# A change to a kernel

A Trainium2 kernel in raw Bass. Each change is traced through the code before it is run; then its result is given, and at the end why.

## The inputs

The reference program's inputs, by name, type and shape:

~~~text
x: float32 [128, 64, 128]
ctx_1024: float32 [128, 64, 128]
mask_1x1xSxS2_ik0: int32 [1, 1, 64, 64]
L0_attn_W_in: float32 [128, 512]
L0_attn_conv_w: float32 [4, 1, 256]
L0_attn_conv_b: float32 [256]
L0_attn_W_x: float32 [256, 96]
L0_attn_W_dt: float32 [64, 256]
L0_attn_b_dt: float32 [256]
L0_attn_A_log: float32 [256, 16]
L0_attn_D: float32 [256]
L0_attn_W_out: float32 [256, 128]
L0_xattn_Wq: float32 [128, 128]
L0_xattn_bq: float32 [128]
L0_xattn_Wk: float32 [128, 128]
L0_xattn_bk: float32 [128]
L0_xattn_Wv: float32 [128, 128]
L0_xattn_bv: float32 [128]
L0_xattn_Wo: float32 [128, 128]
L0_xattn_bo: float32 [128]
L0_ffn_weight: float32 [128, 128]
L0_ffn_aux_weight1: float32 [128, 128]
L0_ffn_aux_weight2: float32 [128, 128]
L0_ffn_bias: float32 [128]
~~~

## The kernel

This version passes the check below. Parts that the changes do not touch are left out, as marked.

~~~python
import numpy as np
import concourse.bass as bass
from concourse import mybir
from contextlib import ExitStack
def decoder_layer(nc, t, out_dram):
    F32, BF16, I32 = mybir.dt.float32, mybir.dt.bfloat16, mybir.dt.int32
    ALU, ACT, AX = mybir.AluOpType, mybir.ActivationFunctionType, mybir.AxisListType
    B, S, D = t["x"].shape
    P = 128
    NB = 8
    R = NB * S
    G = B // NB
    NP = R // P
    CH = t["L0_attn_W_out"].shape[0]
    NH2 = CH // P
    NS = t["L0_attn_A_log"].shape[1]
    KC = t["L0_attn_conv_w"].shape[0]
    DTR = t["L0_attn_W_dt"].shape[0]
    SSP = DTR + 2 * NS
    H = 16
    HD = D // H
    HP = H // 2
    NU = 2 * NP
    SP_ = KC - 1 + S
    VW = HD + 1
    EPS = 1e-5
    NEG = -1.0e30
    QSCALE = float(HD) ** -0.5
    N4, C32 = 4, 32
    NQ = NS // N4
    NG = CH // C32
    STEPS = NQ * NG // 2
    HALF = STEPS // NH2
    def step_of(n):
        half, q, pair = n // HALF, n % HALF // 2, n % 2
        return half, q, half * (NG // NH2) + 2 * pair
    POOL_C = (0, 1, 4, 5, 8, 9, 13)
    def by_pool(n):
        return n in POOL_C
    def products(n, pool):
        return sum(by_pool(i) == pool for i in range(n))
    POOL_STEPS = products(STEPS, True)
    DVE_STEPS = STEPS - POOL_STEPS
    C_PAIRS = [p for p in range(STEPS // 2) if not (by_pool(2 * p) and by_pool(2 * p + 1))]
    assert R == 512 and NH2 == 2 and NP == 4 and SSP == 96 and NS == 16 and STEPS == 16 and G % 2 == 0
    DA_BANK, C_BANK, Y_BANK = 0, 2, 3
    NST = 3
    NDB = 3
    PIECES = [
        [("y1", 3, "T"), ("conv1-", 4, "A")],
        [("outp", 7, "T"), ("pt6", 5, "U"), ("pt7", 6, "U")],
        [("conv1", 4, "A")],
        [("pv3", 6, "U"), ("gate0", 5, "S"), ("x1tr", 7, "T")],
        [("ssp", 4, "A"), ("atr", 7, "U"), ("gate1", 6, "S")],
        [("wo", 7, "U"), ("qT", 5, "T"), ("dt0", 4, "A")],
        [("sc0", 5, "T"), ("dt1", 7, "A")],
        [("v", 4, "T")],
        [("y0", 3, "S"), ("pt0", 5, "T"), ("pt1", 6, "T"), ("x2tr", 7, "U")],
        [("ctr", 4, "S"), ("sc2-", 5, "T")],
        [("pv0", 4, "T"), ("ffn", 7, "U"), ("sc2", 5, "T")],
        [("pt2", 5, "T"), ("pt3", 6, "T")],
        [("xtr", 7, "B"), ("kT", 4, "S"), ("sc4-", 5, "T")],
        [("pv1", 4, "T"), ("sc4", 5, "T"), ("conv0-", 7, "B")],
        [("pt4", 5, "T"), ("pt5", 6, "T"), ("conv0", 7, "B")],
        [("sc6", 5, "T"), ("pv2", 4, "T")]]
    TAIL = [
        [("y1", 3, "T"), ("outp", 7, "T"), ("pt6", 0, "U"), ("pt7", 1, "U"), ("pv3", 4, "U"), ("v", 2, "T"),
         ("x1tr", 3, "T"), ("atr", 0, "U"), ("qT", 7, "T"), ("wo", 4, "U"), ("sc0", 5, "T"), ("sc2", 0, "T"),
         ("sc4", 2, "T"), ("pt0", 7, "T"), ("pt1", 4, "T"), ("sc6", 5, "T"), ("x2tr", 4, "U"), ("pv0", 7, "T"),
         ("pt2", 0, "T"), ("pt3", 1, "T"), ("ffn", 4, "U"), ("pv1", 7, "T"), ("pt4", 2, "T"), ("pt5", 3, "T"),
         ("pv2", 7, "T")],
        [("pt6", 0, "U"), ("pt7", 1, "U"), ("pv3", 4, "U"), ("atr", 2, "U"), ("wo", 7, "U"), ("x2tr", 3, "U"),
         ("ffn", 5, "U")]]
    JOBS = [piece for slot in PIECES for piece in slot if piece[0][-1] != "-"]
    PE_SUBS = (1, 2,)
    def states(k, n):
        return (k * (STEPS // 2) + n // 2) % NST * 2 + n % 2
    def kinds(k):
        return "".join(c for c, first in (("B", -2), ("A", -1), ("S", 0), ("T", 1), ("U", 2), ("V", 3)) if first <= k < first + G)
    def jobs(k, bank=None):
        return [j for j in (JOBS if k < G else TAIL[k - G] if k < G + 2 else []) if j[2] in kinds(k) and bank in (None, j[1])]
    def before(k, bank=None):
        return sum(len(jobs(i, bank)) for i in range(-2, k))
    def bank_of(name, k):
        return next(j[1] for j in jobs(k) if j[0] == name)
    def on_pe(i, k):
        return k < G and i in PE_SUBS
    def pairs(i, k, pe):
        return sum(on_pe(j % NP, j // NP + 1) == pe for j in range((k - 1) * NP + i + 1))
    def ready(name, k):
        return before(k) + [j[0] for j in jobs(k)].index(name) + 1
    def read(name, k):
        bank = bank_of(name, k)
        return before(k, bank) + [j[0] for j in jobs(k, bank)].index(name) + 1
    def read_before(name, bank, k):
        order = [j[0] for j in jobs(k)]
        return before(k, bank) + sum(j[1] == bank for j in jobs(k)[:order.index(name)])
    def added(eng, k, pair):
        if pair == 7:
            eng.wait_ge(work_ready, ready("y1", k + 1))
        elif pair == 3:
            eng.wait_ge(work_ready, ready("y0", k))
        else:
            eng.wait_ge(y_added, k * 6 + (pair if pair > 3 else pair + 1))
    def wait(eng, semaphore, value):
        if value > 0:
            eng.wait_ge(semaphore, value)
    ctx = ExitStack()
    with ctx:
        def sb(name, shape, dt=F32):
            return ctx.enter_context(nc.sbuf_tensor(name, shape, dt))
        def sem(name):
            return ctx.enter_context(nc.semaphore(name))
# ... lines 114 to 142 left out
        v_bd = sb("v_bd", [P, NB, HP, 2 * VW])
# ... lines 144 to 165 left out
        x1T = sb("x1T", [P, R])
        qT = sb("qT", [P, R])
        nmax = sb("nmax", [P, 2, H])
        pr = sb("pr", [P, 2, 2, R])
# ... lines 170 to 174 left out
        attT = sb("attT", [P, R])
# ... lines 176 to 178 left out
        ps = ctx.enter_context(nc.psum_tensor("ps", [P, 8, 512], F32))
        da = ps[:, DA_BANK:DA_BANK + 2, :]
        bc_rows = nc.dram_tensor("bc_rows", [2, 2 * NS, R], F32, kind="Internal").ap()
        dt_rows = nc.dram_tensor("dt_rows", [2, NH2, P, R], F32, kind="Internal").ap()
        u_rows = nc.dram_tensor("u_rows", [2, NH2, P, R], F32, kind="Internal").ap()
# ... lines 184 to 196 left out
        work_ready = sem("work_ready")
# ... lines 198 to 222 left out
        def over_groups(eng, iteration):
            for k in range(-2, G + 3):
                iteration(k, k % 2)
        block = ctx.enter_context(nc.Block())
        @block.sync
        def _(sp):
# ... lines 229 to 259 left out
            def spread_states(dst, first, group, loaded):
                for i in range(N4):
                    sp.dma_start(dst[i * C32:(i + 1) * C32, :],
                                 bc_rows[group % 2, first + i:first + i + 1, :].to_broadcast([C32, R])
                                 ).then_inc(loaded, 16)
            def spread_channels(dst, rows, group, half, loaded, blocks=slice(0, N4)):
                src = rows[group % 2, half].rearrange("(j c) r -> c j r", c=C32)[:, blocks, :]
                for i in range(N4):
                    sp.dma_start(dst[i * C32:(i + 1) * C32, half * N4 + blocks.start:half * N4 + blocks.stop, :],
                                 src).then_inc(loaded, 16)
            def load_c(q, group):
                if group > 0:
                    wait(sp, cs_pool, (group - 1) * POOL_STEPS + products(2 * (q + NQ) + 2, True))
                    wait(sp, c_ready, (group - 1) * len(C_PAIRS) + sum(p <= q + NQ for p in C_PAIRS))
                spread_states(c_rep[:, q, :], NS + N4 * q, group, c_loaded[q])
            def load_keys(first):
                for hh in range(first, first + 4):
                    sp.dma_start(k_bd[hh * HD:(hh + 1) * HD, :, hh % HP, :],
                                 kT[hh * HD:(hh + 1) * HD, :, :]).then_inc(kbd_loaded, 16)
            for k in range(-2, G + 3):
# ... lines 280 to 290 left out
                if "T" in kk:
                    sp.wait_ge(bank_read[bank_of("kT", k - 1)], read("kT", k - 1))
                    if "U" in kk:
                        sp.wait_ge(work_ready, ready("sc6", k - 1))
                    else:
                        sp.wait_ge(pool_const, POOL_CONSTS)
                    for first in range(0, H, 4):
                        load_keys(first)
                if "S" in kk:
# ... lines 300 to 304 left out
                    if "T" in kk:
                        sp.wait_ge(bank_read[bank_of("outp", k)], read("outp", k))
                    sp.dma_start(x_res[:, :, :], x_rows[k]).then_inc(xres_loaded, 16)
                if "A" in kk:
# ... lines 309 to 361 left out
        def _(pe):
# ... lines 363 to 379 left out
            def iteration(k, par):
                kk = kinds(k)
                nxt = 1 - par
                def job(name):
                    wait(pe, bank_read[bank_of(name, k)], read(name, k) - 1)
                    return ps[:, bank_of(name, k), :]
                def wait_read(name):
                    pe.wait_ge(bank_read[bank_of(name, k)], read(name, k))
                def transposes(bank, src):
                    for i in range(NP):
                        last = nc.tensor.transpose(bank[:, i * P:(i + 1) * P], src[:, i, :], ident[:, :])
                    last.then_inc(work_ready, 1)
                def rows_times(bank, lhsT, weights, bias, residual=None):
                    mm(bank, ones_b[:, 0:P], brows[:, bias:bias + D].unsqueeze(1).to_broadcast([SSP, NP, D]),
                       start=True, stop=False, skip_group_check=True)
                    if residual is not None:
                        rows_of(bank, residual)
                    for i in range(NP):
                        last = mm(bank[:, i * D:(i + 1) * D], lhsT[:, i * P:(i + 1) * P], weights,
                                  start=False, stop=True, skip_group_check=True)
                    last.then_inc(work_ready, 1)
                def rows_of(bank, src, first=False):
                    mm(bank, ident[:, :], src.rearrange("p i d -> p (i d)"), start=first, stop=False,
                       skip_group_check=True)
                def scores(i):
# ... lines 405 to 409 left out
                    if i == 0:
                        wait_read("qT")
                        pe.wait_ge(kbd_loaded, k * H * 16)
                    for c in range(2):
                        mm(banks[c], identb[:, :], maskneg[:, :].unsqueeze(1).to_broadcast([P, H // 2, S]),
                           start=True, stop=False, skip_group_check=True)
                    for b in range(2):
                        for c in range(2):
                            half = slice(c * HP * HD, (c + 1) * HP * HD)
                            last = mm(banks[c][b * S:(b + 1) * S, :], qT[half, (2 * i + b) * S:(2 * i + b + 1) * S],
                                      k_bd[half, 2 * i + b, :, :], start=False, stop=True, skip_group_check=True)
                    last.then_inc(scored if on_pe(i, k) else work_ready, 1)
                def less_maxima(i):
                    first = bank_of(f"sc{2 * i}", k)
                    pe.wait_ge(max_ready, (k - 1) * NP + i + 1)
                    for c in range(2):
                        last = mm(ps[:, first + c, :], ident[:, :],
                                  nmax[:, i % 2, c * HP:(c + 1) * HP].unsqueeze(2).to_broadcast([P, HP, S]),
                                  start=False, stop=True, skip_group_check=True)
                    last.then_inc(work_ready, 1)
                def transpose_probs(j):
                    bank = job(f"pt{j}")
                    made = k - 1 if j >= 6 else k
                    if on_pe(j // 2, made):
                        wait_read(f"sc{j // 2 * 2}")
                    else:
                        pe.wait_ge(pr_ready, pairs(j // 2, made, False))
                    for c in range(HP // 2):
                        last = nc.tensor.transpose(bank[:, c * P:(c + 1) * P], pr[:, j // 2 % 2, j % 2, c * P:(c + 1) * P],
                                                   ident[:, :])
                    last.then_inc(work_ready, 1)
                def weigh_values(i):
                    bank = job(f"pv{i}")
                    wait_read(f"pt{2 * i}")
                    wait_read(f"pt{2 * i + 1}")
                    for c in range(HP):
                        src = prT[:, (2 * i + c // 4) % 3, :]
                        for b in range(2):
                            last = mm(bank[b * S:(b + 1) * S, c * 2 * VW:(c + 1) * 2 * VW],
                                      src[:, (c % 4) * P + b * S:(c % 4) * P + (b + 1) * S],
                                      v_bd[:, 2 * i + b, c, :], start=True, stop=True, skip_group_check=True)
                    last.then_inc(work_ready, 1)
                def base_y(half):
                    wait(pe, bank_read[Y_BANK], read("y0", k) if half == 1 else before(k, Y_BANK) + (1 if "T" in kk else 0))
                    mm(ps[:, Y_BANK, :], skip[:, half, :], h[:, par, half, :], start=True, stop=False,
                       skip_group_check=True)
                def add_y(pair, group):
                    for n in (2 * pair, 2 * pair + 1):
                        half, q, first = step_of(n)
                        for c in range(2):
                            j = first % 4 + c
                            last = mm(ps[j * C32:(j + 1) * C32, Y_BANK, :], ysel[:, :],
                                      st[:, states(group, n), c * R:(c + 1) * R],
                                      start=False, stop=q == NQ - 1, skip_group_check=True)
                    last.then_inc(work_ready if pair % NQ == NQ - 1 else y_added, 1)
                def piece(name):
                    first = name[-1] == "-"
                    name = name.strip("-")
# ... lines 468 to 471 left out
                    if kind == "conv":
# ... lines 473 to 478 left out
                        for tap in ((0, 1) if first else (2, 3)):
                            mm(ps[:, bank_of(name, k), :], w_conv[:, tap, c * P:(c + 1) * P],
                               xTp[:, par if c == 0 else nxt, :, tap:tap + S], start=tap == 0, stop=False)
                        if not first:
                            if k == -2:
                                pe.wait_ge(dve_const, DVE_CONV)
                            mm(ps[:, bank_of(name, k), :], brows[:, c * P:(c + 1) * P], ones_b[:, :], start=False,
                               stop=True).then_inc(work_ready, 1)
                    if kind == "gate":
                        mm(job(name), w_in[:, CH + c * P:CH + (c + 1) * P], xTp[:, par, :, KC - 1:],
                           start=True, stop=True).then_inc(work_ready, 1)
                    if kind == "ssp":
                        bank = job(name)
                        if k == -1:
# ... lines 493 to 498 left out
                        last.then_inc(work_ready, 1)
                    if kind == "dt":
                        bank = job(name)
                        wait_read("ssp")
                        mm(bank, w_dt[:, c * P:(c + 1) * P], ssp[:, nxt, :], start=True, stop=True).then_inc(work_ready, 1)
                    if kind == "ctr":
                        pe.wait_ge(ctx_loaded, (k + 1) * 16)
                        transposes(job(name), ctx_in)
                    if kind == "kT":
                        bank = job(name)
                        wait_read("ctr")
                        mm(bank, wT[:, 1, :], ctxT[:, :], start=True, stop=True).then_inc(work_ready, 1)
                    if kind == "v":
                        bank = job(name)
                        for b in range(NB):
# ... lines 514 to 518 left out
                        last.then_inc(work_ready, 1)
                    if kind == "outp":
                        bank = job(name)
                        pe.wait_ge(xres_loaded, k * 16)
                        rows_of(bank, x_res[:, :, :], True)
                        wait_read("y1")
                        for i in range(NP):
                            for c in range(NH2):
                                last = mm(bank[:, i * D:(i + 1) * D], yg[:, c, i * P:(i + 1) * P], w_out[:, c, :],
                                          start=False, stop=c == NH2 - 1, skip_group_check=True)
                        last.then_inc(work_ready, 1)
                    if kind == "x1tr":
                        bank = job(name)
                        wait_read("outp")
                        transposes(bank, x1[:, nxt, :, :])
                    if kind == "qT":
                        bank = job(name)
                        wait_read("x1tr")
                        mm(bank, wT[:, 0, :], x1T[:, :], start=True, stop=True).then_inc(work_ready, 1)
                    if kind == "sc" and (first or not on_pe(c // 2, k)):
                        scores(c // 2)
                    elif kind == "sc":
                        less_maxima(c // 2)
                    if kind == "pt":
                        transpose_probs(c)
                    if kind == "pv":
                        weigh_values(c)
                    if kind == "atr":
                        bank = job(name)
                        wait_read("pv3")
                        transposes(bank, att)
                    if kind == "wo":
                        bank = job(name)
                        wait_read("atr")
                        rows_times(bank, attT, wT[:, 3, :], CH, x1[:, par, :, :])
                    if kind == "x2tr":
                        bank = job(name)
                        wait_read("wo")
                        transposes(bank, x2)
                    if kind == "ffn":
                        bank = job(name)
                        wait_read("x2tr")
                        rows_times(bank, attT, w_ffn[:, :], CH + D)
                def products_of(pair, group):
                    for by in {by_pool(2 * pair), by_pool(2 * pair + 1)}:
                        if by:
                            pe.wait_ge(cs_pool, group * POOL_STEPS + products(2 * pair + 2, True))
                        else:
                            pe.wait_ge(cs_ready, group * DVE_STEPS + products(2 * pair + 2, False))
                if k >= G:
                    for name, _, _ in jobs(k):
                        if name == "y1":
                            products_of(HALF - 1, k - 1)
                            add_y(HALF - 1, k - 1)
                        else:
                            piece(name)
                    return
                for n in range(STEPS):
                    if "T" in kk and n == 0:
                        products_of(HALF - 1, k - 1)
                        add_y(HALF - 1, k - 1)
                    for pair in range(HALF - 1):
                        if "S" in kk and n == 2 * pair + (3 if by_pool(2 * pair + 1) else 2):
                            products_of(pair, k)
                            add_y(pair, k)
                    for name, _, kind in PIECES[n]:
                        if kind in kk:
                            piece(name)
                    if k == -1 and n == 8:
                        attention_weights()
                    if "S" in kk and n in (1, 9):
                        base_y(n // HALF)
            over_groups(pe, iteration)
        @block.scalar
        def _(act):
            A = nc.scalar.activation
            nc.scalar.preload_act_table_set("exp_and_others")
            act.wait_ge(pool_const, POOL_XTP)
            def attention_weights():
                act.wait_ge(consts_in, N_CONSTS * 16)
                for i in range(N4):
                    rows = slice(i * C32, (i + 1) * C32)
                    A(a_rep[rows, :, :], a_all[rows, :, :].rearrange("p g (q i) -> p g q i", i=N4)[:, :, :, i],
                      ACT.Exp).then_inc(act_const, 1)
                act.wait_ge(pe_const, 1)
                A(wT[:, :, :], ps[:, 4, :].rearrange("p (i d) -> p i d", i=4), ACT.Copy).then_inc(act_const, 1)
                A(fT, ps[:, 5, 0:2 * D].rearrange("p (i d) -> p i d", i=2), ACT.Copy).then_inc(act_const, 1)
                act.wait_ge(pe_const, 2)
                A(f_aux, ps[:, 6, 0:D], ACT.Copy).then_inc(act_const, 1)
                A(w_in[:, CH:2 * CH], w_in[:, CH:2 * CH], ACT.Copy, scale=0.5).then_inc(act_const, 1)
                A(bq[:, :], bq[:, :], ACT.Copy, scale=QSCALE).then_inc(act_const, 1)
                act.wait_ge(pe_const, 3)
                A(w_ffn[:, :], ps[:, 7, 0:D], ACT.Copy).then_inc(act_const, 1)
                act.wait_ge(act_const, ACT_CONSTS)
                act.wait_ge(pool_const, POOL_CONSTS)
            def batches(ap):
                return ap.rearrange("p (b s) -> p b s", b=NB)
            def iteration(k, par):
                kk = kinds(k)
                nxt = 1 - par
                def work(name):
                    act.wait_ge(work_ready, ready(name, k))
                    return ps[:, bank_of(name, k), :]
                def rows(bank):
                    return bank.rearrange("p (i d) -> p i d", i=NP)
                def copy(name, dst, func=ACT.Copy, **kw):
                    src = work(name)
                    if len(dst.shape) == 3:
                        src = src.rearrange("p (i d) -> p i d", i=dst.shape[1])
                    A(dst, src, func, **kw).then_inc(bank_read[bank_of(name, k)], 1)
                def exp_da(n):
                    half, q, first = step_of(n)
                    if k == 0 and n == 0:
                        act.wait_ge(dt_begun, N4 * 16)
                    elif n % HALF == 0 or k == 0 and n == 1:
                        act.wait_ge(dt_loaded[half], (k + 1) * N4 * 16)
                    for c in range(2):
                        wait(act, scanned, (k * STEPS + n - 1) * 2 + c + 1)
                        A(batches(da[:, c, :])[:, :, 1:], batches(dt_rep[:, first + c, :])[:, :, 1:], ACT.Exp,
                          scale=a_rep[:, first + c, q:q + 1]).then_inc(exp_ready, 1)
                def copy_c(pair):
                    act.wait_ge(c_loaded[pair % NQ], (k + 1) * N4 * 16)
                    wait(act, cs_ready, k * DVE_STEPS + products(2 * pair, False))
                    A(ps[:, C_BANK, :], c_rep[:, pair % NQ, :], ACT.Copy).then_inc(c_ready, 1)
                def normalise(w, group, src, dst, done):
                    if w < 2:
                        act.wait_ge(rstd_ready[w], group + 1)
                    elif group < G - 3:
                        act.wait_ge(rstd_ready[1], group + 2)
                    else:
                        act.wait_ge(rstd_ready[2], group - (G - 3) + 1)
                    for i in range(NP):
                        last = A(dst[:, i, :], src[:, i, :], ACT.Identity, bias=rstd[:, 3, w, i:i + 1],
                                 scale=rstd[:, 1, w, i:i + 1])
                    last.then_inc(done, 1)
                def exp_probs(i):
                    name, made = f"sc{2 * i}", k - 1 if i == 3 else k
                    bank = bank_of(name, made)
                    if on_pe(i, made):
                        act.wait_ge(work_ready, ready(name, made))
                        A(pr[:, i % 2, :, :], ps[:, bank:bank + 2, :], ACT.Exp).then_inc(bank_read[bank], 1)
                    else:
                        act.wait_ge(bank_read[bank], read(name, made))
                        A(pr[:, i % 2, :, :], pr[:, i % 2, :, :], ACT.Exp).then_inc(pr_ready, 1)
                def copy_probs(i):
                    for j in (2 * i, 2 * i + 1):
                        if j >= 3:
                            pair = (j - 3) // 2
                            act.wait_ge(work_ready, ready(f"pv{pair}", k - 1 if i == 3 else k))
                        copy(f"pt{j}", prT[:, j % 3, :])
                def tanh_conv0(it):
                    act.wait_ge(work_ready, ready("conv0", it))
                    A(th[:, 0, :], ps[:, bank_of("conv0", it), :], ACT.Tanh).then_inc(th_ready[0], 1)
                def pieces_b(m):
                    if m == 13:
                        copy("xtr", xTp[:, par, :, KC - 1:])
                    if m == 15 and k != -1:
                        tanh_conv0(k)
                def step_sizes():
                    wait(act, u_ready, (k + 1) * NH2)
                    for c in range(NH2):
                        wait(act, dt_stored[c], (k + 1) * 16)
                        A(dt[:, c, :], work(f"dt{c}"), ACT.Softplus).then_inc(bank_read[bank_of(f"dt{c}", k)], 1)
                def pieces_a(m):
                    if m == 3:
                        A(th[:, 1, :], work("conv1"), ACT.Tanh).then_inc(th_ready[1], 1)
                    if m == 5:
                        act.wait_ge(work_ready, ready("ssp", k))
                        A(ssp[0:SSP, nxt, :], ps[0:SSP, bank_of("ssp", k), :],
                          ACT.Copy).then_inc(bank_read[bank_of("ssp", k)], 1)
                    if m == 7:
                        step_sizes()
                def pieces_s(m):
                    if m in (4, 5):
                        c = m - 4
                        A(th[:, c, :], work(f"gate{c}"), ACT.Tanh).then_inc(tg_ready, 1)
                    if m == 10:
                        copy("ctr", ctxT[:, :])
                    if m == 13:
                        wait(act, kbd_loaded, k * H * 16)
                        copy("kT", kT[:, :, :], ACT.Identity, bias=bk[:, 0:1])
                def copy_values():
                    v_new = work("v")
                    for e in range(2):
                        half = slice(e * S, (e + 1) * S)
                        last = A(v_bd[half, :, :, e * VW:e * VW + HD],
                                 v_new[half, :].rearrange("p (b c d) -> p b c d", b=NB, d=HD), ACT.Copy)
                    last.then_inc(bank_read[bank_of("v", k)], 1)
                def tanh_ffn():
                    wait(act, o_ready, k - 2)
                    act.wait_ge(work_ready, ready("ffn", k))
                    A(f[:, :, :], ps[:, bank_of("ffn", k), :].rearrange("p (i d) -> p i d", i=NP),
                      ACT.Tanh).then_inc(bank_read[bank_of("ffn", k)], 1)
                def third_norm(group):
                    act.wait_ge(stored, (group + 1) * 16)
                    normalise(2, group, f, o, o_ready)
                def end_t():
                    third_norm(k - 3)
                    exp_probs(3)
                    copy_probs(3)
                    normalise(0, k - 1, rows(work("outp")), x1[:, nxt, :, :], bank_read[bank_of("outp", k)])
                    copy_values()
                    copy("x1tr", x1T[:, :])
                    copy("atr", attT[:, :])
                    copy("qT", qT[:, :], ACT.Identity, bias=bq[:, 0:1], scale=QSCALE)
                    exp_probs(0)
                    normalise(1, k - 2, rows(work("wo")), x2, bank_read[bank_of("wo", k)])
                    copy_probs(0)
                    exp_probs(1)
                    copy("x2tr", attT[:, :])
                    copy_probs(1)
                    exp_probs(2)
                    tanh_ffn()
                    copy_probs(2)
                def end_u():
                    exp_probs(3)
                    copy_probs(3)
                    third_norm(k - 3)
                    copy("atr", attT[:, :])
                    normalise(1, k - 2, rows(work("wo")), x2, bank_read[bank_of("wo", k)])
                    copy("x2tr", attT[:, :])
                    tanh_ffn()
                    third_norm(k - 2)
                def pieces_t(m):
                    if m == 3:
                        normalise(0, k - 1, rows(work("outp")), x1[:, nxt, :, :], bank_read[bank_of("outp", k)])
                    if m == 4:
                        copy("x1tr", x1T[:, :])
                    if m == 6:
                        copy("qT", qT[:, :], ACT.Identity, bias=bq[:, 0:1], scale=QSCALE)
                    if m == 8:
                        copy_values()
                    if m in (8, 11, 14):
                        exp_probs((m - 8) // 3)
                    if m in (9, 12, 15):
                        copy_probs((m - 9) // 3)
                def pieces_u(m):
                    if m == 1:
                        exp_probs(3)
                    if m == 2:
                        copy_probs(3)
                    if m == 5:
                        copy("atr", attT[:, :])
                    if m == 7:
                        normalise(1, k - 2, rows(work("wo")), x2, bank_read[bank_of("wo", k)])
                    if m == 10:
                        copy("x2tr", attT[:, :])
                    if m == 11:
                        tanh_ffn()
                if k == G:
                    end_t()
                    return
                if k > G:
                    if "U" in kk:
                        end_u()
                    return
                if k == 0:
                    act.wait_ge(dve_const, DVE_CONSTS)
                for m in range(STEPS):
                    if k == -1 and m == 11:
# ... lines 779 to 789 left out
                    if "V" in kk and m == 10:
                        third_norm(k - 3)
                    if "S" in kk and m == 5:
                        pieces_s(m)
# ... lines 794 to 797 left out
                    if "B" in kk:
                        pieces_b(m)
                    if "S" in kk and m % 2 == 0 and m // 2 in C_PAIRS and not by_pool(m - 1):
                        copy_c(m // 2)
            over_groups(act, iteration)
        @block.vector
        def _(dve):
            V = nc.vector
            count = {"steps": 0, "consts": 0}
            def const(ins):
                count["consts"] += 1
                ins.then_inc(dve_const, 1)
            def settle():
                dve.wait_ge(dve_const, count["consts"])
# ... lines 812 to 834 left out
            dve.wait_ge(bias_in, 16)
            const(V.tensor_scalar(brow[:, 0:CH], brow[:, 0:CH], 0.5, None, ALU.mult))
            bias_rows(slice(0, CH))
            assert count["consts"] == DVE_CONV
# ... lines 839 to 862 left out
            def iteration(k, par):
                kk = kinds(k)
                nxt = 1 - par
                def step(ins):
                    count["steps"] += 1
                    ins.then_inc(dve_step, 1)
                    dve.wait_ge(dve_step, count["steps"])
                def work(name):
                    dve.wait_ge(work_ready, ready(name, k))
                    return ps[:, bank_of(name, k), :]
                def rows(bank):
                    return bank.rearrange("p (i d) -> p i d", i=NP)
                def statistics(w, src):
                    for i in range(NP):
                        last = V.bn_stats(stats[:, w, i, :], src[:, i, :])
                    step(last)
                    V.memset(unused[:, :], 0.0)
                    for i in range(NP):
                        last = V.bn_aggr(mv[:, w, i, :], stats[:, w, i, :])
                    last.then_inc(ln_stats[w], 1)
                def silu(name, dst, tanh):
                    V.scalar_tensor_tensor(dst, tanh, 1.0, work(name), ALU.add,
                                           ALU.mult).then_inc(bank_read[bank_of(name, k)], 1)
                def scores(i, it):
                    scored = it - 1 if i == 3 else it
                    dve.wait_ge(work_ready, ready(f"sc{2 * i}", scored))
                    bank = bank_of(f"sc{2 * i}", scored)
                    return bank, ps[:, bank:bank + 2, :].rearrange("p c (h s) -> p (c h) s", s=S)
                def pair_max(i, it):
                    made = it - 1 if i == 3 else it
                    if on_pe(i, made):
                        bank = bank_of(f"sc{2 * i}", made)
                        src = ps[:, bank:bank + 2, :].rearrange("p c (h s) -> p (c h) s", s=S)
                        dve.wait_ge(scored, pairs(i, made, True))
                    else:
                        _, src = scores(i, it)
                    if i >= 2 and on_pe(i - 2, made):
                        dve.wait_ge(work_ready, ready(f"sc{2 * i - 4}", made))
                    if i < 2 and made > 1 and on_pe(i + 2, made - 1):
                        dve.wait_ge(work_ready, ready(f"sc{2 * i + 4}", made - 1))
                    V.tensor_reduce(nmax[:, i % 2, :], src, AX.X, ALU.max, negate=True).then_inc(max_ready, 1)
                def subtract_max(i, it):
                    bank, src = scores(i, it)
                    dve.wait_ge(max_ready, (it - (2 if i == 3 else 1)) * NP + i + 1)
                    if i >= 2:
                        dve.wait_ge(work_ready, ready(f"pt{2 * i - 3}", it - 1 if i == 3 else it))
                    V.tensor_tensor(pr[:, i % 2, :, :].rearrange("p c (h s) -> p (c h) s", s=S), src,
                                    nmax[:, i % 2, :].unsqueeze(2).to_broadcast([P, H, S]),
                                    ALU.add).then_inc(bank_read[bank], 1)
                def divide(i, step, it):
                    weighed = it - 1 if i == 2 else it
                    dve.wait_ge(work_ready, ready(f"pv{i}", weighed))
                    bank = bank_of(f"pv{i}", weighed)
                    heads = ps[:, bank, 0:H * VW].rearrange("p (h d) -> p h d", d=VW)
                    step(V.reciprocal(rden[:, i % 2, :], heads[:, :, HD]))
                    V.tensor_tensor(att[:, i, :].rearrange("p (h d) -> p h d", d=HD), heads[:, :, 0:HD],
                                    rden[:, i % 2, :].unsqueeze(2).to_broadcast([P, H, HD]),
                                    ALU.mult).then_inc(bank_read[bank], 1)
                def scan(n):
                    if n % 2 == 0 and k * STEPS + n >= 2 * NST:
                        pair = n // 2 - NST
                        added(dve, k if pair >= 0 else k - 1, pair % (STEPS // 2))
                    for c in range(2):
                        dve.wait_ge(exp_ready, (k * STEPS + n) * 2 + c + 1)
                        if c == 0:
                            dve.wait_ge(dbu_ready, k * STEPS + n + 1)
                        V.tensor_tensor_scan(st[:, states(k, n), c * R:(c + 1) * R], da[:, c, :],
                                             dbu[:, (k * STEPS + n) % NDB, c * R:(c + 1) * R], 0.0, ALU.mult, ALU.add).then_inc(scanned, 1)
                def times_c(n):
                    dve.wait_ge(scanned, (k * STEPS + n + 1) * 2)
                    dve.wait_ge(c_ready, k * len(C_PAIRS) + C_PAIRS.index(n // 2) + 1)
                    both = st[:, states(k, n), :].rearrange("p (c r) -> p c r", c=2)
                    V.tensor_tensor(both, both,
                                    ps[:, C_BANK, :].unsqueeze(1).to_broadcast([P, 2, R]),
                                    ALU.mult).then_inc(cs_ready, 1)
                def gate_y(half):
                    gated = k if half == 0 else k - 1
                    dve.wait_ge(bank_read[bank_of(f"gate{half}", gated)], read(f"gate{half}", gated))
                    V.tensor_tensor(yg[:, half, :], work(f"y{half}"), sg[:, half, :],
                                    ALU.mult).then_inc(bank_read[Y_BANK], 1)
                def first_norm():
                    statistics(0, rows(work("outp")))
                def second_norm():
                    statistics(1, rows(work("wo")))
                def third_norm(group):
                    dve.wait_ge(r3_ready, group + 1)
                    statistics(2, f)
                def end_t():
                    third_norm(k - 3)
                    pair_max(3, k)
                    gate_y(1)
                    divide(2, step, k)
                    subtract_max(3, k)
                    first_norm()
                    divide(3, step, k)
                    second_norm()
                    for i in range(3):
                        pair_max(i, k)
                        subtract_max(i, k)
                    divide(0, step, k)
                    pair_max(3, k + 1)
                    subtract_max(3, k + 1)
                    divide(1, step, k)
                    third_norm(k - 2)
                def end_u():
                    divide(2, step, k)
                    divide(3, step, k)
                    second_norm()
                    third_norm(k - 2)
                def silu_conv0(it):
                    dve.wait_ge(th_ready[0], it + 3)
                    dve.wait_ge(work_ready, ready("conv0", it))
                    V.scalar_tensor_tensor(h[:, it % 2, 0, :], th[:, 0, :], 1.0, ps[:, bank_of("conv0", it), :], ALU.add,
                                           ALU.mult).then_inc(bank_read[bank_of("conv0", it)], 1)
                def second_b(n):
                    if n == 15 and k != -1:
                        silu_conv0(k)
                def first_a(n):
                    if n == 3:
                        dve.wait_ge(th_ready[1], k + 2)
                        silu("conv1", h[:, nxt, 1, :], th[:, 1, :])
                def first_s(n):
                    if n in (4, 5):
                        c = n - 4
                        dve.wait_ge(tg_ready, k * 2 + 1 + c)
                        silu(f"gate{c}", sg[:, c, :], th[:, c, :])
                def first_t(n):
                    if n in (7, 10, 13):
                        pair_max((n - 7) // 3, k)
                    if n in (11, 14):
                        divide((n - 11) // 3, step, k)
                def first_u(n):
                    if n == 0:
                        divide(2, step, k)
                    if n == 3:
                        divide(3, step, k)
                def first_v(n):
                    if n == 4:
                        third_norm(k - 3)
                def second_s(n):
                    if n == 8:
                        gate_y(0)
                def second_t(n):
                    if n == 0:
                        gate_y(1)
                    if n == 1:
                        first_norm()
                    if n in (7, 10, 13) and not on_pe((n - 7) // 3, k):
                        subtract_max((n - 7) // 3, k)
                def second_u(n):
                    if n == 0:
                        pair_max(3, k)
                        subtract_max(3, k)
                    if n == 5:
                        second_norm()
                if k == G:
                    end_t()
                    return
                if k > G:
                    if "U" in kk:
                        end_u()
                    return
                for n in range(STEPS):
                    if k == -1 and n == 8:
                        attention_weights()
                    if "S" in kk:
                        scan(n)
                    if k == 0 and n == 0:
                        silu_conv0(-1)
                    if "V" in kk:
                        first_v(n)
                    if "U" in kk:
                        first_u(n)
# ... lines 1036 to 1039 left out
                    if "S" in kk:
                        first_s(n)
                    if "S" in kk and not by_pool(n):
                        times_c(n)
                    if "T" in kk:
# ... lines 1045 to 1053 left out
        def _(pool):
            Q = nc.gpsimd
# ... lines 1056 to 1066 left out
            def iteration(k, par):
                kk = kinds(k)
                nxt = 1 - par
                def inverse_deviation(w, turn, norms=1):
                    both, some = slice(w, w + norms), slice(0, norms)
                    Q.tensor_tensor(rstd[:, 0, both, :], mv[:, both, :, 1], eps[:, some, :], ALU.add).then_inc(ln_pow[w], 1)
                    pool.wait_ge(ln_pow[w], turn * 3 + 1)
                    Q.tensor_tensor(rstd[:, 1, both, :], rstd[:, 0, both, :], mhalf[:, some, :],
                                    ALU.pow).then_inc(ln_pow[w], 1)
                    pool.wait_ge(ln_pow[w], turn * 3 + 2)
                    Q.tensor_tensor(rstd[:, 2, both, :], rstd[:, 1, both, :], mv[:, both, :, 0],
                                    ALU.mult).then_inc(ln_pow[w], 1)
                    pool.wait_ge(ln_pow[w], turn * 3 + 3)
                    Q.tensor_tensor(rstd[:, 3, both, :], zero[:, some, :], rstd[:, 2, both, :],
                                    ALU.subtract).then_inc(rstd_ready[w], 1)
                def first_norm():
                    pool.wait_ge(ln_stats[0], k)
                    inverse_deviation(0, k - 1)
                def second_norm(with_third):
                    pool.wait_ge(ln_stats[1], k - 1)
                    if with_third:
                        pool.wait_ge(ln_stats[2], k - 2)
                    inverse_deviation(1, k - 2, 2 if with_third else 1)
                def third_norm(group):
                    pool.wait_ge(ln_stats[2], group + 1)
                    inverse_deviation(2, group - (G - 3))
                def dbu_of(n, group):
                    half, q, first = step_of(n)
                    if group == 0 and n == 0:
                        pool.wait_ge(u_begun, N4 * 16)
                    elif n % HALF == 0 or group == 0 and n == 1:
                        pool.wait_ge(u_loaded[half], (group + 1) * N4 * 16)
                    if half == 0 and n % 2 == 0:
                        pool.wait_ge(b_loaded[q], (group + 1) * N4 * 16)
                    wait(pool, scanned, (group * STEPS + n + 1 - NDB) * 2)
                    Q.tensor_tensor(dbu[:, (group * STEPS + n) % NDB, :].rearrange("p (c r) -> p c r", c=2), u_rep[:, first:first + 2, :],
                                    b_rep[:, q, :].unsqueeze(1).to_broadcast([P, 2, R]), ALU.mult).then_inc(dbu_ready, 1)
                def times_c(n):
                    pool.wait_ge(scanned, (k * STEPS + n + 1) * 2)
                    pair = n // 2
                    pool.wait_ge(c_loaded[pair % NQ], (k + 1) * N4 * 16)
                    both = st[:, states(k, n), :].rearrange("p (c r) -> p c r", c=2)
                    Q.tensor_tensor(both, both,
                                    c_rep[:, pair % NQ, :].unsqueeze(1).to_broadcast([P, 2, R]), ALU.mult).then_inc(cs_pool, 1)
                def step_input(c, group):
                    pool.wait_ge(bank_read[bank_of(f"dt{c}", group - 1)], read(f"dt{c}", group - 1))
                    wait(pool, u_stored[c], group * 16)
                    Q.tensor_tensor(u[:, c, :], dt[:, c, :], h[:, group % 2, c, :], ALU.mult).then_inc(u_ready, 1)
                def add_ffn():
                    pool.wait_ge(bank_read[bank_of("ffn", k)], read("ffn", k))
                    wait(pool, o_ready, k - 2)
                    Q.tensor_tensor(f[:, :, :], x2[:, :, :], f[:, :, :], ALU.add).then_inc(r3_ready, 1)
# ... lines 1119 to 1146 left out
N_TAPS, N_SSP, N_CONSTS = 2, 3, 20
POOL_IDENT, POOL_XTP, POOL_CONSTS = 2, 3, 8
ACT_CONSTS = 10
DVE_SSP, DVE_TAPS, DVE_CONV, DVE_CONSTS = 4, 8, 17, 38
_INS = ["x", "ctx_1024", "mask_1x1xSxS2_ik0", "L0_attn_W_in", "L0_attn_conv_w", "L0_attn_conv_b", "L0_attn_W_x",
# ... lines 1152 to 1154 left out
def kernel(**inputs):
# ... lines 1156 to 1161 left out
    for name in _INS:
        a = _np.ascontiguousarray(inputs[name])
        arrays[f"in_{name}_dram"] = a
        args[name] = nc.dram_tensor(f"in_{name}_dram", a.shape, _mybir.dt.from_np(a.dtype), kind="ExternalInput").ap()
    out = nc.dram_tensor("out_0_dram", inputs["x"].shape, _mybir.dt.float32, kind="ExternalOutput").ap()
# ... lines 1167 to 1170 left out
~~~

## The check

Each version is built for the chip and then run in the instruction-level simulator with its race detector on. The run must end, and the outputs must be finite and agree with the reference within bounds. A version can fail by a data race, a semaphore race, a deadlock, NaN or inf, wrong values, a read of memory that it has not written, or a refusal by the build. The simulator fills memory that was never written with NaN and refuses most reads of bytes that still belong to an earlier tile. The race detector takes semaphore waits and drains, with what follows from them, as order. Queue order serves between TensorE's matmuls and transposes, except in the row-tile case below; on another engine it does not order a compute instruction's write after an earlier compute instruction's read, whatever the distance. It also counts as data races, when nothing orders them, two engines on one PSUM bank and 32-partition quadrant, reads included; two matmuls from different row tiles of one tiling mode into one bank and quadrant; and two Pool instructions in which different Q7 cores both read or both write the same 16 partitions, the cores being counted from each operand's start partition. A wait on an engine's compute instruction covers its earlier compute instructions. Most reads of SBUF or PSUM bytes last written under another tensor's name are refused, padding included.

## Change 1, to the kernel above

~~~diff
--- before.py
+++ after.py
@@ -64,27 +64,28 @@
         [("pt4", 5, "T"), ("pt5", 6, "T"), ("conv0", 7, "B")],
         [("sc6", 5, "T"), ("pv2", 4, "T")]]
     TAIL = [
-        [("y1", 3, "T"), ("outp", 7, "T"), ("pt6", 0, "U"), ("pt7", 1, "U"), ("pv3", 4, "U"), ("v", 2, "T"),
-         ("x1tr", 3, "T"), ("atr", 0, "U"), ("qT", 7, "T"), ("wo", 4, "U"), ("sc0", 5, "T"), ("sc2", 0, "T"),
-         ("sc4", 2, "T"), ("pt0", 7, "T"), ("pt1", 4, "T"), ("sc6", 5, "T"), ("x2tr", 4, "U"), ("pv0", 7, "T"),
-         ("pt2", 0, "T"), ("pt3", 1, "T"), ("ffn", 4, "U"), ("pv1", 7, "T"), ("pt4", 2, "T"), ("pt5", 3, "T"),
-         ("pv2", 7, "T")],
+        [("y1", 3, "T"), ("outp", 7, "T"), ("v", 2, "T"), ("pt6", 0, "U"), ("pt7", 1, "U"), ("pv3", 4, "U"),
+         ("x1tr", 3, "T"), ("atr", 0, "U"), ("qT", 7, "T"), ("sc0", 5, "T"), ("sc2-", 0, "T"), ("wo", 4, "U"),
+         ("sc2", 0, "T"), ("pt0", 7, "T"), ("sc4-", 2, "T"), ("pt1", 4, "T"), ("sc6", 5, "T"), ("pt2", 0, "T"),
+         ("pt3", 1, "T"), ("sc4", 2, "T"), ("pv0", 7, "T"), ("x2tr", 4, "U"), ("pt4", 2, "T"), ("pt5", 3, "T"),
+         ("pv1", 7, "T"), ("ffn", 4, "U"), ("pv2", 7, "T")],
         [("pt6", 0, "U"), ("pt7", 1, "U"), ("pv3", 4, "U"), ("atr", 2, "U"), ("wo", 7, "U"), ("x2tr", 3, "U"),
          ("ffn", 5, "U")]]
     JOBS = [piece for slot in PIECES for piece in slot if piece[0][-1] != "-"]
+    TAIL_JOBS = [[piece for piece in slot if piece[0][-1] != "-"] for slot in TAIL]
     PE_SUBS = (1, 2,)
     def states(k, n):
         return (k * (STEPS // 2) + n // 2) % NST * 2 + n % 2
     def kinds(k):
         return "".join(c for c, first in (("B", -2), ("A", -1), ("S", 0), ("T", 1), ("U", 2), ("V", 3)) if first <= k < first + G)
     def jobs(k, bank=None):
-        return [j for j in (JOBS if k < G else TAIL[k - G] if k < G + 2 else []) if j[2] in kinds(k) and bank in (None, j[1])]
+        return [j for j in (JOBS if k < G else TAIL_JOBS[k - G] if k < G + 2 else []) if j[2] in kinds(k) and bank in (None, j[1])]
     def before(k, bank=None):
         return sum(len(jobs(i, bank)) for i in range(-2, k))
     def bank_of(name, k):
         return next(j[1] for j in jobs(k) if j[0] == name)
     def on_pe(i, k):
-        return k < G and i in PE_SUBS
+        return i in PE_SUBS
     def pairs(i, k, pe):
         return sum(on_pe(j % NP, j // NP + 1) == pe for j in range((k - 1) * NP + i + 1))
     def ready(name, k):
@@ -566,7 +567,9 @@
                         else:
                             pe.wait_ge(cs_ready, group * DVE_STEPS + products(2 * pair + 2, False))
                 if k >= G:
-                    for name, _, _ in jobs(k):
+                    for name, _, kind in TAIL[k - G] if k < G + 2 else []:
+                        if kind not in kk:
+                            continue
                         if name == "y1":
                             products_of(HALF - 1, k - 1)
                             add_y(HALF - 1, k - 1)
@@ -651,8 +654,8 @@
                         last = A(dst[:, i, :], src[:, i, :], ACT.Identity, bias=rstd[:, 3, w, i:i + 1],
                                  scale=rstd[:, 1, w, i:i + 1])
                     last.then_inc(done, 1)
-                def exp_probs(i):
-                    name, made = f"sc{2 * i}", k - 1 if i == 3 else k
+                def exp_probs(i, it):
+                    name, made = f"sc{2 * i}", it - 1 if i == 3 else it
                     bank = bank_of(name, made)
                     if on_pe(i, made):
                         act.wait_ge(work_ready, ready(name, made))
@@ -714,24 +717,24 @@
                     normalise(2, group, f, o, o_ready)
                 def end_t():
                     third_norm(k - 3)
-                    exp_probs(3)
+                    exp_probs(3, k)
                     copy_probs(3)
                     normalise(0, k - 1, rows(work("outp")), x1[:, nxt, :, :], bank_read[bank_of("outp", k)])
                     copy_values()
                     copy("x1tr", x1T[:, :])
                     copy("atr", attT[:, :])
                     copy("qT", qT[:, :], ACT.Identity, bias=bq[:, 0:1], scale=QSCALE)
-                    exp_probs(0)
+                    exp_probs(0, k)
+                    exp_probs(1, k)
                     normalise(1, k - 2, rows(work("wo")), x2, bank_read[bank_of("wo", k)])
                     copy_probs(0)
-                    exp_probs(1)
+                    exp_probs(2, k)
+                    copy_probs(1)
+                    exp_probs(3, k + 1)
                     copy("x2tr", attT[:, :])
-                    copy_probs(1)
-                    exp_probs(2)
+                    copy_probs(2)
                     tanh_ffn()
-                    copy_probs(2)
                 def end_u():
-                    exp_probs(3)
                     copy_probs(3)
                     third_norm(k - 3)
                     copy("atr", attT[:, :])
@@ -749,12 +752,12 @@
                     if m == 8:
                         copy_values()
                     if m in (8, 11, 14):
-                        exp_probs((m - 8) // 3)
+                        exp_probs((m - 8) // 3, k)
                     if m in (9, 12, 15):
                         copy_probs((m - 9) // 3)
                 def pieces_u(m):
                     if m == 1:
-                        exp_probs(3)
+                        exp_probs(3, k)
                     if m == 2:
                         copy_probs(3)
                     if m == 5:
@@ -955,13 +958,14 @@
                     subtract_max(3, k)
                     first_norm()
                     divide(3, step, k)
+                    pair_max(0, k)
+                    subtract_max(0, k)
+                    pair_max(1, k)
                     second_norm()
-                    for i in range(3):
-                        pair_max(i, k)
-                        subtract_max(i, k)
-                    divide(0, step, k)
+                    pair_max(2, k)
                     pair_max(3, k + 1)
                     subtract_max(3, k + 1)
+                    divide(0, step, k)
                     divide(1, step, k)
                     third_norm(k - 2)
                 def end_u():
@@ -994,6 +998,7 @@
                 def first_u(n):
                     if n == 0:
                         divide(2, step, k)
+                        pair_max(3, k)
                     if n == 3:
                         divide(3, step, k)
                 def first_v(n):
@@ -1011,7 +1016,6 @@
                         subtract_max((n - 7) // 3, k)
                 def second_u(n):
                     if n == 0:
-                        pair_max(3, k)
                         subtract_max(3, k)
                     if n == 5:
                         second_norm()
~~~

### Trace

**1. The diff, hunk by hunk.**
- `TAIL[0]` is reordered: `v` (bank 2) moves before `pt6`, `pt7`, `pv3`. `sc2-`, `sc4-` appear, and `wo`, `sc0`, `sc4`, `sc6`, `pv0`, `pv1`, `x2tr`, `ffn` move.
- `TAIL_JOBS` drops dash entries, and `jobs(k)` uses it, so `ready`, `read` and `before` count from it.
- `on_pe` loses `k < G`: pairs 1 and 2 at k = G use `less_maxima`, `scored` and `max_ready`.
- The PE tail loop walks `TAIL` with dashes, filtering by kind.
- `exp_probs` takes `it`. ACT `end_t` is reordered, and `exp_probs(3, k + 1)` moves there from `end_u`.
- DVE `end_t` drops `subtract_max(1)` and `(2)` and reorders the rest.
- `pair_max(3, k)` moves from `second_u` to `first_u` at n = 0. It touches `nmax[:, 1]` and `max_ready`.

**2. Counts at k = G.** Kinds are T, U, V. A dash piece runs `scores`, whose last matmul does `last.then_inc(scored if on_pe(i, k) else work_ready, 1)`, so it increments `scored` and not `work_ready`. The bare `sc2` and `sc4` run `less_maxima`, which increments `work_ready` once. Dashes are absent from `TAIL_JOBS`, so the n-th job still gives the n-th increment. `pairs(i, G, True)` counts two per group and PE issues two. `pr_ready` gets pairs 0 and 3, in ACT order 3, 0, 3. The counts agree.

**3. Score banks.** `sc2` holds banks 0 and 1, `sc4` banks 2 and 3, `sc0` and `sc6` banks 5 and 6. Could `pt3` (bank 1) overwrite the second half of `sc2` before it is read? `transpose_probs(3)` takes the branch `wait_read(f"sc{j // 2 * 2}")`, here `sc2`, and `exp_probs(1, G)` reads both banks in one instruction before that increment. `pt5` on bank 3 waits for `sc4` the same way. Part of `scores` is left out, so its own bank waits are not judged.

**4. `nmax` and `pr` in the tail.** Does `pair_max(2, G)` overwrite `nmax[:, 0]` while `subtract_max(0, G)` still reads it on the same engine? It waits on `scored` for `sc4-`. PE reaches `sc4-` only after `pt0`, which waits for `pr_ready`; `exp_probs(0, G)` raises that after `bank_read[5]` shows the subtraction finished. Ordered.

`pair_max(1, G)` follows the previous `subtract_max(3)` through `pt6`, which waits on `pr_ready` before `sc2-`. `pair_max(3, G+1)` waits for `ready("sc2", G)`, so `less_maxima(1)` has read `nmax[:, 1]`.

For `pr`: `exp_probs(2, G)` waits for `sc4`, which PE issues after `pt0` and `pt1`. `exp_probs(1, G)` waits for `sc2`, after `pt6` and `pt7`. `subtract_max(3, G+1)` waits for `ready("pt3", G)`. All closed.

**5. The moved `pair_max(3, k)` in the main loop.** It now follows `divide(2)` at n = 0. That division already waits for `pv2` of k − 1, which comes after `sc6` in slot 15, so the move adds no wait on anything later. `subtract_max(3)` still waits on `max_ready`.

**6. `v` moved: bank 2.** Bank 2 is also `C_BANK`, whose DVE readers do not increment `bank_read[2]`. Before `v`, PE runs `y1` with `products_of(7, G-1)`. Steps 14 and 15 are DVE steps, so it waits for `cs_ready` at (G−1)·9 + 9. All C reads have then completed, and the bank is free.

**7. `v` moved: the buffer `v_bd`.** PE order is now `y1, outp, v, pt6, pt7, pv3`. `copy_values` does `v_new = work("v")`, meaning `work_ready >= ready("v", G)` = before(G) + 3, then writes `v_bd[half, :, :, e * VW:e * VW + HD]` for all eight batches.

`pv3` is a U piece and uses the older group's values. `weigh_values(3)` reads `v_bd[:, 2 * i + b, c, :]`, batches 6 and 7. Its completion is `work_ready` before(G) + 6. The buffer is declared once, `[P, NB, HP, 2 * VW]`, with no parity index, so these are the same bytes. Formerly `v` followed `pv3` in the list, so `ready("v")` covered that read; now 3 < 6 and it does not.

**8. Does another wait of ACT cover `pv3`?** ACT before `copy_values` in `end_t`:
- `third_norm(G-3)` waits on a store and on `rstd_ready` of an older norm.
- `exp_probs(3, G)` waits for `bank_read` of `sc6` of G − 1.
- `copy_probs(3)` waits for `pv1` and `pv2` of G − 1 and for `pt6` and `pt7`, at most before(G) + 5.
- `normalise(0, G-1, …)` waits for `outp` (before(G) + 2) and `rstd_ready[0] >= G`.

The last depends on Pool's `first_norm`, which waits for `ln_stats[0]` from DVE. In DVE `end_t`, `first_norm()` stands before `divide(3, step, k)`, the one that waits for `pv3`, so that chain does not contain it either. The other DVE work ahead of it is `divide(2)` (`pv2`), `gate_y(1)` and `subtract_max(3)` (`pt3` of G − 1).

`pv3` itself starts only after the ACT copies of `pt6` and `pt7` (`wait_read`), just ahead of `normalise` and `copy_values`. So the write of `v_bd` by ACT and its read by PE are both released with nothing between them. The Trainium skill's overview page says engines run in parallel and are ordered only through semaphores; queue position on PE gives ACT no order past the value it waits for. This is an unordered write after read, and if the write lands first, `pv3` takes the wrong group's values.

**9. The remaining tail, for a cycle.** `sc2` needs `max_ready` from `pair_max(1)`, placed before `second_norm`. `wo` needs `atr`, copied before `exp_probs(0)`. `sc4` needs `pair_max(2)`, released by `sc4-`. `copy_probs(1)` needs `pv0`, which needs only `copy_probs(0)` and bank 7. `exp_probs(3, G+1)` needs `pt3` and `sc6`, both issued before `sc4`. `pv1` needs `divide(0)`, and `pv2` needs `divide(1)` and `copy_probs(2)`. No cycle appears in the printed lines. In `end_u`, `copy_probs(3)` finds `pr` made in `end_t`.

**10. Weighing.** The score machinery in the tail closes. The early `v` leaves `copy_values` unordered with the `v_bd` read of `pv3` at k = G, and this missing order exists on every schedule. The forecast is a data race on `v_bd`, with wrong values only as a consequence.

Verdict before the run: it fails with a data race (chance of passing: 5 in 100).

### Result

The version failed with a data race.

~~~text
RaceCondition: Single-core race (core 0)
WRITE(v_bd) without proper synchronization with prior op READ(v_bd) which is PE instruction #3539, but this WRITE is only synchronized with PE instructions through #3538.
Prior Instruction I-6548 :  PE Matmult wait:S[bank1_read]>=1 out=[dt.float32@ps_set+2048:[[4096, 64], [1, 18]]] in=[dt.float32@v_bd_set+864:[[1152, 128], [1, 18]], dt.float32@prT_set:[[1536, 128], [1, 64]]] start_tensor_calc=True stop_tensor_calc=True tile_size=(128, 64) tile_position=(0, 0) 
Current Instruction I-9388 : ACT Activation wait:S[work_ready]>=547 out=[dt.float32@v_bd_set:[[1152, 64], [18, 64], [1, 8]]] in=[dt.float32@ps_set+1024:[[4096, 64], [1, 512]], 0, 1, 0] func=ActivationFunctionType.Copy 
~~~

## Trying a fix

Steps 7 and 8 found this fault. The ACT write I-9388 waits for 547 on `work_ready`, before(G) + 3, while the PE read of `v_bd` belongs to `pv3`, before(G) + 6 = 550. Copying `x1tr` first makes ACT wait for 551, and `v` keeps its new place.

~~~diff
--- before.py
+++ after.py
@@ -721,6 +721,6 @@
                     copy_probs(3)
                     normalise(0, k - 1, rows(work("outp")), x1[:, nxt, :, :], bank_read[bank_of("outp", k)])
+                    copy("x1tr", x1T[:, :])
                     copy_values()
-                    copy("x1tr", x1T[:, :])
                     copy("atr", attT[:, :])
                     copy("qT", qT[:, :], ACT.Identity, bias=bq[:, 0:1], scale=QSCALE)
~~~

The wait for `x1tr` covers every matmul of `pv3` before `v_bd` is written. `x1tr` needs `outp`, not `v`, so no cycle appears; `copy_values` still precedes `exp_probs(0, k)` and thus `pt0`, `sc4-` and `pv0`. No count changes. The remaining risk is a second fault in the reordered tail, such as an early increment of `max_ready` by `pair_max(3, k + 1)` or a bank wait in the left-out part of `scores`. Chance of passing: 80 in 100.

The patched version passed the check.

The run confirms that the wait for `x1tr` orders the write of `v_bd`, and that nothing else in the reordered tail trips the check; the patched version was not run on a chip. It cures the fault and keeps the whole change. `copy_values` now waits one job beyond `pv3`. Another place to mend is `TAIL[0]`, with `v` put back behind `pv3`; that was not run.

## Why change 1 failed

Where one engine reads a buffer held once and another overwrites the same bytes, the overwrite needs a wait that reaches the last reader, directly or through a chain of waits. The rule comes from the Trainium skill's overview: engines run in parallel and only semaphores order them. In the kernel before change 1 `v` followed `pv3`, so `ready("v")` covered the read.

A chip is exposed too: if ACT wins, `pv3` mixes in the wrong group's values. Whether timing lets that happen is not run.

The trace in hindsight. The forecast was right. Steps 7 and 8 decided it.

One statement is false. Step 9: "which needs only `copy_probs(0)` and bank 7". In PE's order `pv0` stands behind `pt2`, `pt3` and `sc4`, so it also needs `exp_probs(1)` and `pair_max(2)`. No cycle follows, and the patched version, with the same order in `TAIL[0]`, passed. Step 8's list of the DVE work ahead of `first_norm()` is also incomplete: it leaves out `third_norm(k - 3)` and `pair_max(3, k)`, which do not wait for `pv3` either.

That pass also settles for the check the order closed in steps 3 to 6. Step 3 left the unprinted bank waits of `scores` open. No second fault was named.

To carry over. When a job list is reordered and waits are counted from positions in it, recheck every buffer that the consumer of a moved or overtaken job overwrites: its last readers may now stand later than the count waited for.
